# A change to a kernel

A Trainium2 kernel in Tile for eight cores. Each change is traced through the code before it is run; then its result is given, and at the end why.

## The reference

~~~python
import numpy as np
import jax
import jax.numpy as jnp
def _softmax(x, axis=-1):
    return jax.nn.softmax(x, axis=axis)
def _gelu(x):
    return jax.nn.gelu(x, approximate=True)
def _silu(x):
    return jax.nn.silu(x)
def _sigmoid(x):
    return jax.nn.sigmoid(x)
def _layernorm(x, axis=-1, eps=1e-05):
    m = jnp.mean(x, axis=axis, keepdims=True)
    v = jnp.var(x, axis=axis, keepdims=True)
    return (x - m) / jnp.sqrt(v + eps)
def _scatter_add(tgt, idx, src, axis=0):
    return tgt.at[idx].add(src)
def _segment_sum(src, seg, n):
    return jax.ops.segment_sum(src, seg, n)
kernel_name = 'mk_xattn_ffn_d1_seqx_r4_bf0003'
def setup_float32(seed: int=0):
    np.random.seed(seed)
    _w = jnp.asarray
    def _rec_inputs():
        import jax
        import jax.numpy as jnp
        _rk = jax.random.key(0)
        x = 7.22e-05 + 1 * jax.random.normal(jax.random.fold_in(_rk, 1), (32, 112, 256), jnp.float32)
        _lenS = 112 - jax.random.randint(jax.random.fold_in(_rk, 7), (32,), 0, max(1, 112 // 4) + 1, jnp.int32)
        _lenS2 = 375 - jax.random.randint(jax.random.fold_in(_rk, 8), (32,), 0, max(1, 375 // 4) + 1, jnp.int32)
        _ctx_768P = jax.random.normal(jax.random.fold_in(_rk, 11), (32, 16, 192), jnp.float32)
        _ctx_768c = jax.random.dirichlet(jax.random.fold_in(_rk, 511), 0.3 * jnp.ones((16,), jnp.float32), (32, 375))
        _ctx_768t = jnp.einsum('bsk,bkd->bsd', _ctx_768c, _ctx_768P)
        _ctx_768t = _ctx_768t * jax.lax.rsqrt(jnp.mean(jnp.square(_ctx_768t)) + 1e-12) * 0.953939
        ctx_768 = 2.09791e-05 + 1.00001 * (_ctx_768t + 0.3 * jax.random.normal(jax.random.fold_in(_rk, 611), (32, 375, 192), jnp.float32))
        return (x, ctx_768)
    x, ctx_768 = _rec_inputs()
    def _L0_xattn_setup():
        import jax, jax.numpy as jnp
        import numpy as np
        HEADS = 8
        DIM_HEAD = 64
        SCALE = DIM_HEAD ** (-0.5)
        key = jax.random.key(0)
        ks = jax.random.split(key, 7)
        b, n, m = (4, 512, 256)
        qd, cd, inner = (256, 192, HEADS * DIM_HEAD)
        s = lambda fan_in: 1.0 / np.sqrt(fan_in)
        return {'x': jax.random.normal(ks[0], (b, n, qd), jnp.float32), 'context': jax.random.normal(ks[1], (b, m, cd), jnp.float32), 'Wq': jax.random.normal(ks[2], (qd, inner), jnp.float32) * s(qd), 'Wk': jax.random.normal(ks[3], (cd, inner), jnp.float32) * s(cd), 'Wv': jax.random.normal(ks[4], (cd, inner), jnp.float32) * s(cd), 'Wout': jax.random.normal(ks[5], (inner, qd), jnp.float32) * s(inner), 'bout': jax.random.normal(ks[6], (qd,), jnp.float32) * 0.01}
    _L0_xattn_all = _L0_xattn_setup()
    _L0_xattn_in = {k: v for k, v in _L0_xattn_all.items() if k in ('Wq', 'Wk', 'Wv', 'Wout', 'bout')}
    del _L0_xattn_all
    def _L0_ffn_setup():
        import jax, jax.numpy as jnp
        import numpy as np
        B, S, D = (2, 512, 256)
        H = 512
        E = 8
        K = 2
        HS = 512 * 1
        SCALE = 1.0 / float(np.sqrt(D))
        key = jax.random.key(0)
        ks = jax.random.split(key, 9)
        init = 0.02
        return {'x': jax.random.normal(ks[0], (B, S, D), dtype=jnp.float32), 'Wr': jax.random.normal(ks[1], (D, E), dtype=jnp.float32) * init, 'rb': jnp.zeros((E,), dtype=jnp.float32), 'W1': jax.random.normal(ks[2], (E, D, H), dtype=jnp.float32) * init, 'W2': jax.random.normal(ks[3], (E, H, D), dtype=jnp.float32) * init, 'W3': jax.random.normal(ks[4], (E, D, H), dtype=jnp.float32) * init, 'Ws1': jax.random.normal(ks[5], (D, HS), dtype=jnp.float32) * init, 'Ws2': jax.random.normal(ks[6], (HS, D), dtype=jnp.float32) * init, 'Ws3': jax.random.normal(ks[7], (D, HS), dtype=jnp.float32) * init}
    _L0_ffn_all = _L0_ffn_setup()
    _L0_ffn_in = {k: v for k, v in _L0_ffn_all.items() if k in ('Wr', 'rb', 'W1', 'W2', 'W3', 'Ws1', 'Ws2', 'Ws3')}
    del _L0_ffn_all
    return {'x': x, 'ctx_768': ctx_768, 'L0_xattn_Wq': _L0_xattn_in['Wq'], 'L0_xattn_Wk': _L0_xattn_in['Wk'], 'L0_xattn_Wv': _L0_xattn_in['Wv'], 'L0_xattn_Wout': _L0_xattn_in['Wout'], 'L0_xattn_bout': _L0_xattn_in['bout'], 'L0_ffn_Wr': _L0_ffn_in['Wr'], 'L0_ffn_rb': _L0_ffn_in['rb'], 'L0_ffn_W1': _L0_ffn_in['W1'], 'L0_ffn_W2': _L0_ffn_in['W2'], 'L0_ffn_W3': _L0_ffn_in['W3'], 'L0_ffn_Ws1': _L0_ffn_in['Ws1'], 'L0_ffn_Ws2': _L0_ffn_in['Ws2'], 'L0_ffn_Ws3': _L0_ffn_in['Ws3']}
def reference_float32(x, ctx_768, L0_xattn_Wq, L0_xattn_Wk, L0_xattn_Wv, L0_xattn_Wout, L0_xattn_bout, L0_ffn_Wr, L0_ffn_rb, L0_ffn_W1, L0_ffn_W2, L0_ffn_W3, L0_ffn_Ws1, L0_ffn_Ws2, L0_ffn_Ws3):
    import jax
    import jax.numpy as jnp
    def _L0_xattn_ref(x, context, Wq, Wk, Wv, Wout, bout):
        import jax, jax.numpy as jnp
        import numpy as np
        HEADS = 8
        DIM_HEAD = 64
        SCALE = DIM_HEAD ** (-0.5)
        b, n, _ = x.shape
        m = context.shape[1]
        q = (x @ Wq).reshape(b, n, HEADS, DIM_HEAD)
        k = (context @ Wk).reshape(b, m, HEADS, DIM_HEAD)
        v = (context @ Wv).reshape(b, m, HEADS, DIM_HEAD)
        sim = jnp.einsum('bihd,bjhd->bhij', q, k) * SCALE
        attn = jax.nn.softmax(sim, axis=-1)
        out = jnp.einsum('bhij,bjhd->bihd', attn, v).reshape(b, n, HEADS * DIM_HEAD)
        return out @ Wout + bout
    def _L0_ffn_ref(x, Wr, rb, W1, W2, W3, Ws1, Ws2, Ws3):
        import jax, jax.numpy as jnp
        import numpy as np
        B, S, D = (2, 512, 256)
        H = 512
        E = 8
        K = 2
        HS = 512 * 1
        SCALE = 1.0 / float(np.sqrt(D))
        logits = jnp.einsum('bsd,de->bse', x, Wr) * SCALE
        _, idx = jax.lax.top_k(logits + rb, K)
        gathered = jnp.take_along_axis(logits, idx, axis=-1)
        w = jax.nn.softmax(gathered, axis=-1)
        w_full = jnp.sum(jax.nn.one_hot(idx, E, dtype=x.dtype) * w[..., None], axis=-2)
        h = jnp.einsum('bsd,edh->bseh', x, W1) * jax.nn.silu(jnp.einsum('bsd,edh->bseh', x, W3))
        expert_out = jnp.einsum('bseh,ehd->bsed', h, W2)
        out = jnp.einsum('bsed,bse->bsd', expert_out, w_full)
        hs = jnp.einsum('bsd,dh->bsh', x, Ws1) * jax.nn.silu(jnp.einsum('bsd,dh->bsh', x, Ws3))
        out = out + jnp.einsum('bsh,hd->bsd', hs, Ws2)
        return out
    x = x + _L0_xattn_ref(_layernorm(x, axis=-1), ctx_768, L0_xattn_Wq, L0_xattn_Wk, L0_xattn_Wv, L0_xattn_Wout, L0_xattn_bout)
    x = x + _L0_ffn_ref(_layernorm(x, axis=-1), L0_ffn_Wr, L0_ffn_rb, L0_ffn_W1, L0_ffn_W2, L0_ffn_W3, L0_ffn_Ws1, L0_ffn_Ws2, L0_ffn_Ws3)
    return x
_drawn_inputs = setup_float32
def setup_float32(seed=0):
    import zlib
    import numpy as np
    out = dict(_drawn_inputs(seed))
    spreads = {'L0_ffn_rb': (0.0, 0.472)}
    factors = {'L0_xattn_bout': 6.182,
     'L0_ffn_Wr': 8.0,
     'L0_ffn_W1': 3.823,
     'L0_ffn_W2': 3.824,
     'L0_ffn_W3': 3.868,
     'L0_ffn_Ws1': 2.677,
     'L0_ffn_Ws3': 2.714}
    for name, (base, spread) in spreads.items():
        noise = np.random.default_rng([zlib.crc32(name.encode()), seed]).standard_normal(out[name].shape)
        drawn = base * np.exp(spread * noise) if base else spread * noise
        out[name] = jnp.asarray(drawn.astype(out[name].dtype))
    for name, factor in factors.items():
        out[name] = (out[name] * factor).astype(out[name].dtype)
    return out
def setup_inputs():
    return {k: jnp.asarray(v).astype(jnp.bfloat16) for k, v in setup_float32(0).items()}
def reference(**inputs):
    out = reference_float32(**{k: v.astype(jnp.float32) for k, v in inputs.items()})
    return jax.tree.map(lambda v: v.astype(jnp.bfloat16), out)
~~~

## The kernel

This version passes the check below. Parts that the changes do not touch are left out, as marked.

~~~python
import concourse.bass as bass
import concourse.tile as tile
from concourse import mybir
from concourse import replica_groups as rg
from concourse import dve_ops
from concourse.masks import make_identity, make_upper_triangular
BF = mybir.dt.bfloat16
F32 = mybir.dt.float32
HF = mybir.dt.float16
ACT = mybir.ActivationFunctionType
ALU = mybir.AluOpType
AX = mybir.AxisListType
NB, T, D, S, C, H, DH = 4, 112, 256, 375, 192, 8, 64
J = 125
TOK = NB * T
E, HID = 8, 512
HT = 2 * T
BIG = 3.0e38
NMIN = 32
ETS = mybir.EngineType
GENG = [ETS.PE, ETS.Activation, ETS.DVE, ETS.Pool]
SHARD = ("core_a", "core_b", "hbm")
def input_shard_spec():
    return {"x": (SHARD, None, None), "ctx_768": (SHARD, None, None)}
def kernel(tc, ins, outs):
    nc = tc.nc
    x_in, ctx_in = ins["x"], ins["ctx_768"]
    out = outs[0]
    with tc.sbuf_pool(name="const", bufs=1) as cp, tc.sbuf_pool(name="work", bufs=3) as wp:
        x = cp.tile([T, NB, D], BF, name="x")
        ctx = cp.tile([J, NB, 3, C], BF, name="ctx")
        wq = cp.tile([128, 2, 512], BF, name="wq")
        wk = cp.tile([96, 2, 512], BF, name="wk")
        wv = cp.tile([96, 2, 512], BF, name="wv")
        wo = cp.tile([128, 4, D], BF, name="wo")
        cr = ctx_in[:, :, :].rearrange("b (p r) c -> p b r c", r=3)
        nc.sync.dma_start(out=ctx[:, 0:1], in_=cr[:, 0:1])
        nc.scalar.dma_start(out=x[:], in_=x_in[:, :, :].rearrange("b t d -> t b d"))
        nc.sync.dma_start(out=wk[:], in_=ins["L0_xattn_Wk"][:, :].rearrange("(k p) n -> p k n", p=96))
        nc.scalar.dma_start(out=wq[:], in_=ins["L0_xattn_Wq"][:, :].rearrange("(k p) n -> p k n", p=128))
        nc.sync.dma_start(out=wv[:], in_=ins["L0_xattn_Wv"][:, :].rearrange("(k p) n -> p k n", p=96))
        nc.sync.dma_start(out=ctx[:, 1:4], in_=cr[:, 1:4])
        bout = cp.tile([T, D], BF, name="bout")
        rb = cp.tile([T, E], BF, name="rb")
        wr = cp.tile([128, 2, E], BF, name="wr")
        nc.sync.dma_start(out=bout[:], in_=ins["L0_xattn_bout"][:].unsqueeze(0).to_broadcast([T, D]))
        nc.sync.dma_start(out=rb[:], in_=ins["L0_ffn_rb"][:].unsqueeze(0).to_broadcast([T, E]))
        nc.sync.dma_start(out=wr[:], in_=ins["L0_ffn_Wr"][:, :].rearrange("(k p) n -> p k n", p=128))
        nc.sync.dma_start(out=wo[:], in_=ins["L0_xattn_Wout"][:, :].rearrange("(k p) n -> p k n", p=128))
        ident = cp.tile([128, 128], BF, name="ident")
        w1 = cp.tile([128, 9, 2, HID], BF, name="w1")
        w3 = cp.tile([128, 9, 2, HID], BF, name="w3")
        w2 = cp.tile([128, 9, 4, D], BF, name="w2")
        nc.sync.dma_start(out=w1[:, 8], in_=ins["L0_ffn_Ws1"][:, :].rearrange("(k p) n -> p k n", p=128))
        nc.sync.dma_start(out=w3[:, 8], in_=ins["L0_ffn_Ws3"][:, :].rearrange("(k p) n -> p k n", p=128))
        nc.sync.dma_start(out=w2[:, 8], in_=ins["L0_ffn_Ws2"][:, :].rearrange("(k p) n -> p k n", p=128))
        for e in range(E):
            nc.sync.dma_start(out=w1[:, e], in_=ins["L0_ffn_W1"][e, :, :].rearrange("(k p) n -> p k n", p=128))
            nc.sync.dma_start(out=w3[:, e], in_=ins["L0_ffn_W3"][e, :, :].rearrange("(k p) n -> p k n", p=128))
            nc.sync.dma_start(out=w2[:, e], in_=ins["L0_ffn_W2"][e, :, :].rearrange("(k p) n -> p k n", p=128))
        idh = cp.tile([128, 128], HF, name="idh")
        mhalf = cp.tile([T, NB], F32, name="mhalf")
        qT = cp.tile([128, 4, TOK], HF, name="qT")
        kT = cp.tile([128, 4, NB, S], HF, name="kT")
        v = cp.tile([J, NB, 3, H, DH + 1], HF, name="v")
        ctxT = cp.tile([96, NB, 2, 3, J], BF, name="ctxT")
        xb = cp.tile([T, NB, D], F32, name="xb")
        oT = cp.tile([128, NB, 4, T], HF, name="oT")
        x1 = cp.tile([T, NB, D], F32, name="x1")
        xnT = cp.tile([128, 2, TOK], HF, name="xnT")
        x2T = cp.tile([128, 2, TOK], HF, name="x2T")
        mv = cp.tile([T, 2, NB, 2], F32, name="mv")
        rz = cp.tile([T, NB, 2, 4], F32, name="rz")
        rs = cp.tile([T, 2, NB], F32, name="rs")
        def ln_stats(src, i, b):
            st = wp.tile([T, 6], F32, name="bnst")
            nc.vector.bn_stats(out=st[:], in_=src)
            nc.vector.bn_aggr(out=mv[:, i, b, :], in_=st[:])
        def ln_rstd(i, lo, hi):
            nc.vector.tensor_scalar(out=rs[:, i, lo:hi], in0=mv[:, i, lo:hi, 1], scalar1=1e-5, scalar2=None, op0=ALU.add)
            nc.gpsimd.tensor_tensor(out=rs[:, i, lo:hi], in0=rs[:, i, lo:hi], in1=mhalf[:, 0:hi - lo], op=ALU.pow)
        def ln_apply(dst, src, i, b):
            nc.vector.tensor_scalar(out=dst, in0=src, scalar1=mv[:, i, b, 0:1], scalar2=rs[:, i, b:b + 1], op0=ALU.subtract, op1=ALU.mult)
        xn = cp.tile([T, NB, D], HF, name="xn")
        x2 = cp.tile([128, NB, D], HF, name="x2")
        yT = [cp.tile([128, 2, 704], BF, name=f"yT{i}") for i in range(2)]
        mine = cp.tile([T, NB, D], BF, name="mine")
        every = cp.tile([T, NB, 8, D], BF, name="every")
        orr = out[:, :, :].rearrange("(r b) t d -> t b r d", r=8)
        zz = cp.tile([128, 512], BF, name="zz")
        lt = cp.tile([T, T], BF, name="lt")
        ones = cp.tile([T, 128], BF, name="ones")
        iota1 = cp.tile([128, 256], BF, name="iota1")
        iota8 = cp.tile([T, E], F32, name="iota8")
        slots = cp.tile([T, 2 * HT], HF, name="slots")
        exs = [cp.tile([J, 3, 2, 4, 128], BF, name=f"ex{i}") for i in range(2)]
        class Half:
            pass
        ybuf = [cp.tile([128, 2, 256], BF, name=f"ye{i}") for i in range(5)]
        hs = []
        for i in range(2):
            q = Half()
            q.i, q.b0, q.t0 = i, 2 * i, i * HT
            q.rkm = cp.tile([128, 2, E], F32, name=f"rkm{i}")
# ... lines 105 to 110 left out
        A, B = hs
        with tc.psum_pool(name="ps", bufs=4) as pp:
            def consts():
                for t in exs:
                    nc.gpsimd.memset(t[:, :, :, :, T:128], 0.0)
                nc.gpsimd.memset(v[:, :, :, :, DH:DH + 1], 1.0)
                nc.gpsimd.tensor_tensor(out=xb[:], in0=x[:], in1=bout[:].unsqueeze(1).to_broadcast([T, NB, D]), op=ALU.add)
                nc.gpsimd.memset(x2[96:128], 0.0)
                nc.gpsimd.memset(ones[:], 1.0)
                make_upper_triangular(nc, lt[:], val=1.0, diag=False)
                nc.gpsimd.iota(iota1[:], pattern=[[1, 256]], base=1, channel_multiplier=0, allow_small_or_imprecise_dtypes=True)
                nc.gpsimd.iota(iota8[:], pattern=[[1, E]], base=0, channel_multiplier=0, allow_small_or_imprecise_dtypes=True)
                nc.gpsimd.iota(slots[:], pattern=[[1, 2 * HT]], base=0, channel_multiplier=0, allow_small_or_imprecise_dtypes=True)
                for q in hs:
                    nc.gpsimd.memset(q.rkm[:], 0.0)
                for t in ybuf:
                    nc.gpsimd.memset(t[:], 0.0)
            def load_ctx(b, eng="v"):
                pt = pp.tile([96, 2, 3, 128], BF, name="mm")
                for r in range(3):
                    for k in range(2):
                        nc.tensor.transpose(pt[:, k, r, 0:J], ctx[:, b, r, k * 96:(k + 1) * 96], ident[:J, :J])
                (nc.scalar.copy if eng == "a" else nc.vector.tensor_copy)(out=ctxT[:, b], in_=pt[:, :, :, 0:J])
            def kproj(b, m, eng):
                pk = pp.tile([128, S], F32, name="mm")
                for k in range(2):
                    nc.tensor.matmul(pk[:], wk[:, k, m * 128:(m + 1) * 128], ctxT[:, b, k].rearrange("p r j -> p (r j)"), start=k == 0, stop=k == 1)
                if eng == "a":
                    nc.scalar.copy(out=kT[:, m, b, :], in_=pk[:])
                else:
                    nc.vector.tensor_copy(out=kT[:, m, b, :], in_=pk[:])
            def vproj(b, r, eng):
                pv = pp.tile([J, 512], F32, name="mm")
                for k in range(2):
                    nc.tensor.matmul(pv[:], ctxT[:, b, k, r, :], wv[:, k, :], start=k == 0, stop=k == 1)
                src = pv[:].rearrange("p (h d) -> p h d", h=H)
                if eng == "a":
                    nc.scalar.copy(out=v[:, b, r, :, 0:DH], in_=src)
                else:
                    nc.vector.tensor_copy(out=v[:, b, r, :, 0:DH], in_=src)
            def qtrans(h):
                pt = pp.tile([128, 2, HT], HF, name="mm")
                for b in range(2):
                    for k in range(2):
                        nc.tensor.transpose(pt[:, k, b * T:(b + 1) * T], xn[:, 2 * h + b, k * 128:(k + 1) * 128], idh[:T, :T])
                nc.vector.tensor_copy(out=xnT[:, :, h * HT:(h + 1) * HT], in_=pt[:])
            def qproj(h, m, eng):
                hs_ = slice(h * HT, (h + 1) * HT)
                pq = pp.tile([128, HT], F32, name="mm")
                for k in range(2):
                    nc.tensor.matmul(pq[:], wq[:, k, m * 128:(m + 1) * 128], xnT[:, k, hs_], start=k == 0, stop=k == 1)
                (nc.scalar.copy if eng == "a" else nc.vector.tensor_copy)(out=qT[:, m, hs_], in_=pq[:])
            def scores(b, r):
                ex = exs[b % 2]
                if 1:
                    s = pp.tile([J, 2, 512], F32, name="s", bufs=2)
                    for m in range(4):
                        for g in range(2):
                            nc.tensor.matmul(s[:, g, m * T:(m + 1) * T], kT[g * 64:(g + 1) * 64, m, b, r * J:(r + 1) * J],
                                             qT[g * 64:(g + 1) * 64, m, b * T:(b + 1) * T], start=True, stop=True)
                    nc.scalar.activation(out=ex[:, r, :, :, 0:T], in_=s[:, :, 0:4 * T].rearrange("p g (m t) -> p g m t", m=4), func=ACT.Exp, scale=0.125)
            def av(b):
                ex = exs[b % 2]
                pos_[b] = []
                for g in range(2):
                    po = pp.tile([128, 4, 128], F32, name="mm")
                    for m in range(4):
                        for r in range(3):
                            nc.tensor.matmul(po[:, m, 0:DH + 1], ex[:, r, g, m, :], v[:, b, r, 2 * m + g, :], start=r == 0, stop=r == 2)
                    pos_[b].append(po)
            def norm(b):
                o = wp.tile([T, 4, 2, DH], HF, name="o", bufs=2)
                for g, po in enumerate(pos_[b]):
                    nc.vector.reciprocal(out=rz[:, b, g], in_=po[0:T, :, DH])
                for g, po in enumerate(pos_[b]):
                    nc.vector.tensor_tensor(out=o[:, :, g], in0=po[0:T, :, 0:DH], in1=rz[:, b, g].unsqueeze(2).to_broadcast([T, 4, DH]), op=ALU.mult)
                os_[b] = o
            def otrans(b, eng="v"):
                pt = pp.tile([128, 4, T], HF, name="mm")
                for m in range(4):
                    nc.tensor.transpose(pt[:, m, :], os_[b][:, m].rearrange("p g d -> p (g d)"), idh[:T, :T])
                (nc.scalar.copy if eng == "a" else nc.vector.tensor_copy)(out=oT[:, b], in_=pt[:])
            os_, pos_ = {}, {}
            def oproj(b):
                px = pp.tile([T, D], F32, name="mm")
                for m in range(4):
                    nc.tensor.matmul(px[:], oT[:, b, m, :], wo[:, m, :], start=m == 0, stop=m == 3)
                nc.vector.tensor_tensor(out=x1[:, b, :], in0=px[:], in1=xb[:, b, :], op=ALU.add)
            def stats2(b, fill=iter(())):
                st = wp.tile([T, 6], F32, name="bnst")
                nc.vector.bn_stats(out=st[:], in_=x1[:, b, :])
                next(fill, None)
                nc.vector.bn_aggr(out=mv[:, 1, b, :], in_=st[:])
                next(fill, None)
                ln_rstd(1, b, b + 1)
                for _ in fill:
                    pass
            def ln2(b):
                ln_apply(x2[0:T, b, :], x1[:, b, :], 1, b)
            def x2t(b, eng="v"):
                pt = pp.tile([128, 2, T], HF, name="mm")
                for k in range(2):
                    nc.tensor.transpose(pt[:, k, :], x2[0:T, b, k * 128:(k + 1) * 128], idh[:T, :T])
                (nc.scalar.copy if eng == "a" else nc.vector.tensor_copy)(out=x2T[:, :, b * T:(b + 1) * T], in_=pt[:])
            def ptile(shape, dt=F32):
                return pp.tile(shape, dt, name="mm")
            def safe1(q):
                z = rz[:, q.b0:q.b0 + 2].rearrange("p b g m -> p (b g m)")
                q.cok = wp.tile([T, 2, 16], BF, name="cok", bufs=1)
                nc.gpsimd.tensor_scalar(out=q.cok[:, 0], in0=z, scalar1=1e-30, scalar2=None, op0=ALU.is_ge)
                nc.gpsimd.tensor_scalar(out=q.cok[:, 1], in0=z, scalar1=1e20, scalar2=None, op0=ALU.is_le)
            def safe2(q):
                pc = ptile([1, 32])
                nc.tensor.matmul(pc[:], ones[:, 0:1], q.cok[:].rearrange("p k z -> p (k z)"), start=True, stop=True)
                q.cnt = wp.tile([1, 1], mybir.dt.int32, name="cnt")
                with nc.allow_low_precision(reason="a count up to 3584"):
                    nc.vector.tensor_reduce(out=q.cnt[:], in_=pc[:], axis=AX.X, op=ALU.add)
            def guard(q):
                _, vals = nc.values_load_multi_w_load_instructions(q.cnt[:], engines=GENG, min_val=0, max_val=32 * T,
                                                                   skip_runtime_bounds_check_because="a sum of 32 x 112 zeros and ones")
                with tc.If(vals[0] < 32 * T, preferred_fallthrough_block=False):
                    for b in (q.b0, q.b0 + 1):
                        exact(b)
                    if q.i:
                        w = wp.tile([1, 1], F32, name="f")
                        nc.scalar.activation(out=w[:], in_=x1[0:1, 0, 0:1], func=ACT.Silu)
            def exact(b):
                p, pn = (mine[:, 2 * i:2 * i + 2, :].rearrange("p b d -> p (b d)")[:, 0:S] for i in range(2))
                pT = yT[1][0:J, 0, 0:3 * T].rearrange("p (r t) -> p r t", r=3)
                of = yT[1][:, 1, 0:4 * T].rearrange("p (m t) -> p m t", m=4)
                for m in range(4):
                    for g in range(2):
                        gs = slice(g * 64, (g + 1) * 64)
                        ps = ptile([T, S])
                        nc.tensor.matmul(ps[:], qT[gs, m, b * T:(b + 1) * T], kT[gs, m, b, :], start=True, stop=True)
                        f = wp.tile([T, 4], F32, name="f")
# ... lines 247 to 266 left out
            def route1(q):
                q.pl = ptile([T, 2, E])
                for b in range(2):
                    for k in range(2):
                        nc.tensor.matmul(q.pl[:, b, :], x2T[:, k, q.t0 + b * T:q.t0 + (b + 1) * T], wr[:, k, :], start=k == 0, stop=k == 1)
                sel = wp.tile([T, 2, E], F32, name="sel")
                lg = wp.tile([T, 2, E], F32, name="lg", bufs=1)
                yield
                nc.vector.scalar_tensor_tensor(out=sel[:], in0=q.pl[:], scalar=0.0625, in1=rb[:].unsqueeze(1).to_broadcast([T, 2, E]), op0=ALU.mult, op1=ALU.add)
                yield
                nc.scalar.copy(out=lg[:], in_=q.pl[:])
                mx = wp.tile([T, 2, 8], F32, name="mx")
                ix = wp.tile([T, 2, 8], mybir.dt.uint32, name="ix")
                yield
                for b in range(2):
                    nc.vector.max(out=mx[:, b], in_=sel[:, b])
                yield
                for b in range(2):
                    nc.vector.max_index(out=ix[:, b], in_max=mx[:, b], in_values=sel[:, b])
                yield
                idx = wp.tile([T, 2, 2], F32, name="idx")
                nc.vector.tensor_copy(out=idx[:].rearrange("p k b -> p b k"), in_=ix[:, :, 0:2])
                yield
                G = wp.tile([T, 2, 4, E], BF, name="G")
                q.G = G
                i8 = iota8[:].unsqueeze(1).to_broadcast([T, 4, E])
                ib = idx[:].rearrange("p k b -> p (k b)").unsqueeze(2).to_broadcast([T, 4, E])
                nc.vector.tensor_tensor(out=G[:, 0], in0=i8, in1=ib, op=ALU.is_equal)
                nc.vector.tensor_tensor(out=G[:, 1], in0=i8, in1=ib, op=ALU.is_gt)
                yield
                q.M = wp.tile([T, 2, 2, E], BF, name="M")
                nc.vector.tensor_tensor(out=q.M[:], in0=G[:, :, 0:2], in1=G[:, :, 2:4], op=ALU.add)
                df = wp.tile([T, 2, E], F32, name="df")
                t2 = wp.tile([T, 2, E], F32, name="t2")
                dl = q.dl = wp.tile([T, 2], F32, name="dl")
                nc.vector.tensor_tensor(out=df[:], in0=G[:, 0, 0:2], in1=G[:, 0, 2:4], op=ALU.subtract)
                yield
                nc.vector.tensor_tensor(out=t2[:], in0=df[:], in1=lg[:], op=ALU.mult)
                yield
                nc.vector.tensor_reduce(out=dl[:], in_=t2[:], axis=AX.X, op=ALU.add)
            def route2(q):
                M = q.M
                rk = ptile([128, 4, 2 * E])
                q.rk = rk
                cn = rk[:, 2, :].rearrange("p (s e) -> p s e", s=2)
                for b in range(2):
                    nc.tensor.matmul(cn, ones[:], M[:, :, b, :], start=b == 0, stop=b == 1)
                nc.tensor.matmul(rk[0:T, 0, 0:E], lt[:], M[:, 0, 0, :], start=True, stop=True)
                nc.tensor.matmul(rk[0:T, 0, E:2 * E], lt[:], M[:, 0, 1, :], start=True, stop=False)
                nc.tensor.matmul(rk[0:T, 0, E:2 * E], ones[:, 0:T], M[:, 0, 0, :], start=False, stop=True)
                yield
                ci = wp.tile([1, 2, E], mybir.dt.int32, name="ci")
                nc.vector.tensor_scalar(out=ci[:, 0], in0=rk[0:1, 2, 0:E], scalar1=float(NMIN), scalar2=None, op0=ALU.max)
                nc.vector.tensor_copy(out=ci[:, 1], in_=rk[0:1, 2, E:2 * E])
                q.ci = ci
                yield
                nc.vector.scalar_tensor_tensor(out=q.rkm[0:T], in0=rk[0:T, 0, :].rearrange("p (b e) -> p b e", b=2), scalar=1.0, in1=M[:, 0], op0=ALU.add, op1=ALU.mult)
                q.pos = wp.tile([T, 2, E], F32, name="pos")
                offc = wp.tile([T, E], F32, name="offc")
                nc.vector.tensor_copy(out=offc[:], in_=rk[0:T, 2, E:2 * E])
                yield
                nc.vector.tensor_tensor(out=q.pos[:], in0=rk[0:T, 0, :].rearrange("p (b e) -> p b e", b=2), in1=offc[:].unsqueeze(1).to_broadcast([T, 2, E]), op=ALU.add)
            def route3(q):
                th = wp.tile([T, 2], F32, name="th")
                nc.scalar.activation(out=th[:], in_=q.dl[:], func=ACT.Tanh, scale=0.03125)
                q.w = wp.tile([T, 2, 2], F32, name="w")
                for k, sg in ((0, 1.0), (1, -1.0)):
                    nc.gpsimd.tensor_scalar(out=q.w[:, k], in0=th[:], scalar1=sg, scalar2=1.0, op0=ALU.mult, op1=ALU.add)
            def late_regs(q):
                _, v4 = nc.values_load_multi_w_load_instructions(q.ci[:, 1, 4:8], engines=[ETS.DVE], min_val=0, max_val=2 * HT,
                                                                 skip_runtime_bounds_check_because="a prefix sum of counts of 448 slots")
                q.offv = {4 + i: v4[i] for i in range(1, 4)}
            def regs(q, engs):
                why = "a count of tokens, at least NMIN, or a prefix sum of counts of 448 slots"
                for e in engs:
                    if e == ETS.Pool:
                        _, q.off = nc.values_load_multi_w_load_instructions(q.ci[:, 1], engines=[e], min_val=0, max_val=2 * HT, skip_runtime_bounds_check_because=why)
                    else:
                        _, q.ns[e] = nc.values_load_multi_w_load_instructions(q.ci[:, 0], engines=[e], min_val=NMIN, max_val=HT, skip_runtime_bounds_check_because=why)
            def shapes(q, h, engs):
                r = slice(h, h + 4)
                for e in engs:
                    ns = q.ns[e][r]
                    if e == ETS.PE:
                        nc.tensor.move_shape(q.sp[r], [[(1, n)] for n in ns])
                    elif e == ETS.DVE:
                        nc.vector.move_shape(q.sv[r], [[(1, n)] for n in ns])
                        nc.vector.move_shape(q.sw[r], [[(1, n), (256, 2)] for n in ns])
                    else:
                        nc.scalar.move_shape(q.sa[r], [[(1, n), (256, 2)] for n in ns])
            def places(q):
                pk = wp.tile([T, 2, 2, E], F32, name="pk")
                nc.vector.tensor_tensor(out=pk[:], in0=q.G[:, 0].rearrange("p (k b) e -> p k b e", k=2),
                                        in1=q.pos[:].unsqueeze(1).to_broadcast([T, 2, 2, E]), op=ALU.mult)
                pkr = wp.tile([T, 2, 2], F32, name="pkr")
                nc.vector.tensor_reduce(out=pkr[:].rearrange("p k b -> p (k b)"), in_=pk[:].rearrange("p k b e -> p (k b) e"), axis=AX.X, op=ALU.add)
                yield
                oh = wp.tile([T, 2, 2, 2 * HT], HF, name="oh", bufs=2)
                q.PT = wp.tile([T, 4, HT], HF, name="PT", bufs=2)
# ... lines 366 to 377 left out
            def shared_up(q, pr, defer=False, pool=False):
                if pr == 0:
                    q.hTs = wp.tile([128, 4, 256], BF, name="hTs", bufs=2)
                hT = q.hTs
                if 1:
                    pt = pp.tile([128, 2, 2, 256], F32, name="s", bufs=2)
# ... lines 384 to 388 left out
                    sl = wp.tile([128, 2, 256], BF, name="sl")
# ... lines 390 to 397 left out
            def shared_down(q, b):
                hT = q.hTs
                if 1:
                    py = ptile([T, D])
                    for m in range(4):
                        nc.tensor.matmul(py[:], hT[:, m, b * T:(b + 1) * T], w2[:, 8, m, :], start=m == 0, stop=m == 3)
                    nc.vector.tensor_tensor(out=x1[:, q.b0 + b, :], in0=py[:], in1=x1[:, q.b0 + b, :], op=ALU.add)
            st = {}
            def pick(q, e):
                sv = q.sv[e]
                P = wp.tile([128, 2, 256], BF, name="P", bufs=4)
                st[q.i, e] = P
                for b in range(2):
                    nc.vector.tensor_scalar(out=P[:, b, 0:HT].shape_from_register(sv), in0=iota1[:, 0:HT].shape_from_register(sv),
                                            scalar1=q.rkm[:, b, e:e + 1], scalar2=None, op0=ALU.is_equal)
            def gather(q, e):
                sp, sa = q.sp[e], q.sa[e]
                P = st[q.i, e]
                g = ptile([128, 2, 256])
                for c in range(2):
                    for b in range(2):
                        nc.tensor.matmul(g[:, c, 0:HT].shape_from_register(sp), x2[:, q.b0 + b, c * 128:(c + 1) * 128], P[:, b, 0:HT].shape_from_register(sp),
                                         start=b == 0, stop=b == 1)
                xg = wp.tile([128, 2, 256], BF, name="xg", bufs=5)
                nc.scalar.activation(out=xg[:, :, 0:HT].shape_from_register(sa), in_=g[:, :, 0:HT].shape_from_register(sa), func=ACT.Copy)
                st[q.i, e] = [xg, None]
            def up(q, e, pr):
                sp, sa, sw = q.sp[e], q.sa[e], q.sw[e]
                xg = st[q.i, e][0]
                if pr == 0:
                    st[q.i, e][1] = wp.tile([128, 4, 256], BF, name="hT", bufs=4)
                hT = st[q.i, e][1]
                pt = pp.tile([128, 2, 2, 256], F32, name="s", bufs=2)
# ... lines 431 to 436 left out
                sl = wp.tile([128, 2, 256], BF, name="sl")
# ... lines 438 to 440 left out
            def down(q, e):
# ... lines 442 to 453 left out
                if e in q.offv:
                    nc.vector.tensor_copy(out=yT[q.i][:, :, bass.ds(q.offv[e], HT)], in_=ye[:, :, 0:HT])
                else:
                    nc.gpsimd.tensor_copy(out=yT[q.i][:, :, bass.ds(q.off[e], HT)], in_=ye[:, :, 0:HT])
            def combine(q, cc):
                ys = wp.tile([T, 4, D], BF, name="ys", bufs=1)
                for h in range(2):
                    pt = None if q.i else ptile([T, 2, D], BF)
                    for c in range(2 * h, 2 * h + 2):
                        if q.i:
                            pt = pp.tile([T, 1, D], BF, name="s", bufs=2) if h else ptile([T, 1, D], BF)
                        for k in range(2):
                            nc.tensor.transpose(pt[:, 0 if q.i else c % 2, k * 128:(k + 1) * 128], yT[q.i][:, k, c * T:(c + 1) * T], ident[:])
                        if q.i:
                            (nc.vector.tensor_copy if c % 2 else nc.scalar.copy)(out=ys[:, c], in_=pt[:, 0])
                    if not q.i:
                        (nc.vector.tensor_copy if h else nc.scalar.copy)(out=ys[:, 2 * h:2 * h + 2], in_=pt[:])
                    yield
                for b in range(2):
# ... lines 473 to 478 left out
            def send(cc, bs, queues):
                n = 4
                for arm in tc.SwitchCoreId([ETS.Pool] + list(dict.fromkeys(e for e, _ in queues))):
# ... lines 482 to 486 left out
                    if rank == 0:
                        for g, (_, queue) in enumerate(queues):
                            for b in bs:
                                rs_ = slice(n * g, n * g + n)
                                cc.wait_inc(cc.sems[2 * b + g], sum(bin(m).count("1") for m in masks[rs_]), acquire=[every[:, b, rs_]])
                                queue.dma_start(out=orr[:, b, rs_], in_=every[:, b, rs_])
            def warm(n, cols=512, tag="mm"):
                pd = pp.tile([128, 512] if tag == "mm" else [128, 1024], F32, name=tag, bufs=4 if tag == "mm" else 2)
                for _ in range(n):
                    nc.tensor.matmul(pd[:, 0:cols], zz[:, 0:128], zz[:, 0:cols], start=True, stop=True)
            def attention():
                make_identity(nc, ident[:])
                nc.gpsimd.memset(mhalf[:], -0.5)
                nc.vector.memset(zz[:], 0.0)
                nc.vector.tensor_copy(out=idh[:], in_=ident[:])
                warm(5)
                load_ctx(0)
                warm(2)
                for b in range(2):
                    ln_stats(x[:, b, :], 0, b)
                ln_rstd(0, 0, 2)
                for m in range(4):
                    kproj(0, m, "a")
                ln_stats(x[:, 2, :], 0, 2)
                for b in range(2):
                    ln_apply(xn[:, b, :], x[:, b, :], 0, b)
                vproj(0, 0, "a")
                qtrans(0)
                ln_stats(x[:, 3, :], 0, 3)
                ln_rstd(0, 2, NB)
                consts()
                vproj(0, 1, "a")
                for m in range(4):
                    qproj(0, m, "a" if m % 2 else "v")
                load_ctx(1)
                scores(0, 0)
                scores(0, 1)
                vproj(0, 2, "v")
                for b in range(2, NB):
                    ln_apply(xn[:, b, :], x[:, b, :], 0, b)
                ra = route1(A)
                def ra1(k):
                    for _ in range(k):
                        next(ra, None)
                for b in range(3):
                    kproj(b + 1, 0, "v")
                    if b == 2:
                        safe2(A)
                    if b:
                        ln2(b - 1)
                    kproj(b + 1, 1, "a")
                    if b == 0:
                        scores(0, 2)
                    kproj(b + 1, 2, "v")
                    if b == 2:
                        av(b)
                        norm(b)
                        x2t(b - 1, "a")
                        kproj(b + 1, 3, "a")
                        guard(A)
                        ra1(2)
                        otrans(b)
                        ra1(1)
                    else:
                        kproj(b + 1, 3, "a")
                    if b == 1:
                        av(b)
                        norm(b)
                        x2t(b - 1, "a")
                    if b < 2:
                        load_ctx(b + 2)
                    if b == 0:
                        qtrans(1)
                        av(0)
                        norm(0)
                    scores(b + 1, 0)
                    scores(b + 1, 1)
                    if b == 0:
                        qproj(1, 0, "v")
                    if b == 1:
                        otrans(b)
                    vproj(b + 1, 0, "v" if b else "a")
                    if b == 2:
                        ra1(3)
                    if b == 0:
                        otrans(b)
                    if b == 1:
                        safe1(A)
                    if b == 0:
                        qproj(1, 1, "v")
                    vproj(b + 1, 1, "a")
                    if b == 2:
                        ra1(2)
                    oproj(b)
                    if b == 0:
                        qproj(1, 2, "v")
                    if b == 2:
                        vproj(b + 1, 2, "a")
                        scores(b + 1, 2)
                        rank = route2(A)
                        next(rank)
                        stats2(b, rank)
                        regs(A, [ETS.DVE, ETS.Pool])
                        shapes(A, 0, [ETS.DVE])
                        A.rest = ra
                    else:
                        stats2(b)
                        vproj(b + 1, 2, "a")
                        scores(b + 1, 2)
                    if b == 0:
                        qproj(1, 3, "v")
            def ffn(cc):
                rb_ = route1(B)
                def rb1(k):
                    for _ in range(k):
                        next(rb_, None)
                tw = wp.tile([1, 1], F32, name="f")
                nc.scalar.activation(out=tw[:], in_=x1[0:1, 0, 0:1], func=ACT.Silu)
                regs(A, [ETS.Activation])
                shapes(A, 0, [ETS.Activation])
                mul0 = shared_up(A, 0, True)
                av(3)
                norm(3)
                shared_up(A, 1, pool=True)
                regs(A, [ETS.PE])
                shapes(A, 0, [ETS.PE])
                pick(A, 0)
                ln2(2)
                otrans(3)
                gather(A, 0)
                x2t(2, "a")
                safe1(B)
                pick(A, 1)
# ... lines 620 to 628 left out
                def go_up(i, pr):
                    if i < n:
                        q, e = items[i]
                        shared_up(q, pr, pool=pr == 1) if e < 0 else up(q, e, pr)
                def go_pick(i):
                    if i < n and items[i][1] >= 0:
                        pick(*items[i])
                def go_gather(i):
                    if i < n and items[i][1] >= 0:
                        gather(*items[i])
                def go_down(i):
                    if i >= 0:
                        q, e = items[i]
                        if e < 0:
                            shared_down(q, 0)
                        else:
                            down(q, e)
                def nx(g, k=1):
                    return lambda: [next(g, None) for _ in range(k)]
                AL = [ETS.DVE, ETS.Activation, ETS.PE]
# ... lines 649 to 655 left out
                def run(table, i):
                    for f in table.get(i, ()):
                        f()
# ... lines 659 to 679 left out
~~~

## The check

Each version is built for the chip and then run in the instruction-level simulator with its race detector on. The run must end, and the outputs must be finite and agree with the reference within bounds. A version can fail by a data race, a semaphore race, a deadlock, NaN or inf, wrong values, a read of memory that it has not written, or a refusal by the build. The simulator fills memory that was never written with NaN and refuses most reads of bytes that still belong to an earlier tile. Tile gives a tile its slot at its first write; tiles of one tag take their slots in the order in which the code first writes them, while other ready work may be reordered; a deadlock over slots is found when the kernel is built. The race detector takes semaphore waits and drains, with what follows from them, as order. Queue order serves between TensorE's matmuls and transposes, except in the row-tile case below; on another engine it does not order a compute instruction's write after an earlier compute instruction's read, whatever the distance. It also counts as data races, when nothing orders them, two engines on one PSUM bank and 32-partition quadrant, reads included; two matmuls from different row tiles of one tiling mode into one bank and quadrant; and two Pool instructions in which different Q7 cores both read or both write the same 16 partitions, the cores being counted from each operand's start partition. A wait on an engine's compute instruction covers its earlier compute instructions. Most reads of SBUF or PSUM bytes last written under another tensor's name are refused, padding included.

## Change 1, to the kernel above

~~~diff
--- before.py
+++ after.py
@@ -30,16 +30,23 @@
         x = cp.tile([T, NB, D], BF, name="x")
         ctx = cp.tile([J, NB, 3, C], BF, name="ctx")
         wq = cp.tile([128, 2, 512], BF, name="wq")
-        wk = cp.tile([96, 2, 512], BF, name="wk")
-        wv = cp.tile([96, 2, 512], BF, name="wv")
+        wk = cp.tile([128, 512], BF, name="wk")
+        wk2 = cp.tile([128, 512], BF, name="wk2")
+        wv = cp.tile([128, 512], BF, name="wv")
+        wv2 = cp.tile([128, 512], BF, name="wv2")
         wo = cp.tile([128, 4, D], BF, name="wo")
         cr = ctx_in[:, :, :].rearrange("b (p r) c -> p b r c", r=3)
         nc.sync.dma_start(out=ctx[:, 0:1], in_=cr[:, 0:1])
-        nc.scalar.dma_start(out=x[:], in_=x_in[:, :, :].rearrange("b t d -> t b d"))
-        nc.sync.dma_start(out=wk[:], in_=ins["L0_xattn_Wk"][:, :].rearrange("(k p) n -> p k n", p=96))
+        xr = x_in[:, :, :].rearrange("b t d -> t b d")
+        nc.scalar.dma_start(out=x[:, 0:2], in_=xr[:, 0:2])
+        nc.sync.dma_start(out=wk[:], in_=ins["L0_xattn_Wk"][0:128, :])
+        nc.scalar.dma_start(out=wk2[0:64], in_=ins["L0_xattn_Wk"][128:C, :])
+        nc.sync.dma_start(out=wv[:], in_=ins["L0_xattn_Wv"][0:128, :])
+        nc.sync.dma_start(out=wv2[0:64], in_=ins["L0_xattn_Wv"][128:C, :])
         nc.scalar.dma_start(out=wq[:], in_=ins["L0_xattn_Wq"][:, :].rearrange("(k p) n -> p k n", p=128))
-        nc.sync.dma_start(out=wv[:], in_=ins["L0_xattn_Wv"][:, :].rearrange("(k p) n -> p k n", p=96))
-        nc.sync.dma_start(out=ctx[:, 1:4], in_=cr[:, 1:4])
+        nc.sync.dma_start(out=ctx[:, 1:2], in_=cr[:, 1:2])
+        nc.scalar.dma_start(out=x[:, 2:4], in_=xr[:, 2:4])
+        nc.sync.dma_start(out=ctx[:, 2:4], in_=cr[:, 2:4])
         bout = cp.tile([T, D], BF, name="bout")
         rb = cp.tile([T, E], BF, name="rb")
         wr = cp.tile([128, 2, E], BF, name="wr")
@@ -63,7 +70,7 @@
         qT = cp.tile([128, 4, TOK], HF, name="qT")
         kT = cp.tile([128, 4, NB, S], HF, name="kT")
         v = cp.tile([J, NB, 3, H, DH + 1], HF, name="v")
-        ctxT = cp.tile([96, NB, 2, 3, J], BF, name="ctxT")
+        ctxT = cp.tile([128, NB, 2, 3, J], BF, name="ctxT")
         xb = cp.tile([T, NB, D], F32, name="xb")
         oT = cp.tile([128, NB, 4, T], HF, name="oT")
         x1 = cp.tile([T, NB, D], F32, name="x1")
@@ -125,29 +132,62 @@
                     nc.gpsimd.memset(q.rkm[:], 0.0)
                 for t in ybuf:
                     nc.gpsimd.memset(t[:], 0.0)
+                for b in range(2, NB):
+                    dup_ctx(b, nc.gpsimd)
             def load_ctx(b, eng="v"):
-                pt = pp.tile([96, 2, 3, 128], BF, name="mm")
+                pt = pp.tile([128, 2, 3, 128], BF, name="mm")
                 for r in range(3):
-                    for k in range(2):
-                        nc.tensor.transpose(pt[:, k, r, 0:J], ctx[:, b, r, k * 96:(k + 1) * 96], ident[:J, :J])
-                (nc.scalar.copy if eng == "a" else nc.vector.tensor_copy)(out=ctxT[:, b], in_=pt[:, :, :, 0:J])
-            def kproj(b, m, eng):
-                pk = pp.tile([128, S], F32, name="mm")
-                for k in range(2):
-                    nc.tensor.matmul(pk[:], wk[:, k, m * 128:(m + 1) * 128], ctxT[:, b, k].rearrange("p r j -> p (r j)"), start=k == 0, stop=k == 1)
-                if eng == "a":
-                    nc.scalar.copy(out=kT[:, m, b, :], in_=pk[:])
+                    nc.tensor.transpose(pt[:, 0, r, 0:J], ctx[:, b, r, 0:128], ident[:J, :J])
+                for r in range(3):
+                    nc.tensor.transpose(pt[:, 1, r, 0:J], ctxd(b)[:, r], ident[:J, :J])
+                evac(eng, ctxT[:, b], pt[:, :, :, 0:J])
+            def evac(eng, out, in_):
+                (nc.scalar.copy if eng == "a" else nc.vector.tensor_copy)(out=out, in_=in_)
+            def ctxd(b):
+                return yT[b % 2][0:J, 0, 0:384].rearrange("p (r c) -> p r c", r=3)
+            def dup_ctx(b, eng):
+                eng.tensor_copy(out=ctxd(b).rearrange("p r (g c) -> p r g c", g=2), in_=ctx[:, b, :, 128:C].unsqueeze(2).to_broadcast([J, 3, 2, 64]))
+            def kbanks(b):
+                banks[b, 0] = [pp.tile([128, S], F32, name="mm") for _ in range(4)]
+            def vbanks(b, tag="mm"):
+                if tag == "mm":
+                    banks[b, 1] = [pp.tile([J, 512], F32, name="mm") for _ in range(4)]
                 else:
-                    nc.vector.tensor_copy(out=kT[:, m, b, :], in_=pk[:])
-            def vproj(b, r, eng):
-                pv = pp.tile([J, 512], F32, name="mm")
-                for k in range(2):
-                    nc.tensor.matmul(pv[:], ctxT[:, b, k, r, :], wv[:, k, :], start=k == 0, stop=k == 1)
-                src = pv[:].rearrange("p (h d) -> p h d", h=H)
-                if eng == "a":
-                    nc.scalar.copy(out=v[:, b, r, :, 0:DH], in_=src)
-                else:
-                    nc.vector.tensor_copy(out=v[:, b, r, :, 0:DH], in_=src)
+                    banks[b, 1] = [t[:, g] for t in [pp.tile([J, 2, 512], F32, name="s", bufs=2) for _ in range(2)] for g in range(2)]
+            def k128(b, m, eng=None):
+                first = eng is None
+                nc.tensor.matmul(banks[b, 0][m][:, 0:S], wk[:, m * 128:(m + 1) * 128], ctxT[:, b, 0].rearrange("p r j -> p (r j)"), start=first, stop=not first)
+                if eng:
+                    evac(eng, kT[:, m, b, :], banks[b, 0][m][:, 0:S])
+            def k64(b, engs=None):
+                first = engs is None
+                for i in range(2):
+                    for g in range(2):
+                        m, gs = 2 * i + g, slice(g * 64, (g + 1) * 64)
+                        nc.tensor.matmul(banks[b, 0][m][:, 0:S], wk2[gs, m * 128:(m + 1) * 128], ctxT[gs, b, 1].rearrange("p r j -> p (r j)"), start=first, stop=not first)
+                    for m in (2 * i, 2 * i + 1):
+                        if engs:
+                            evac(engs[m], kT[:, m, b, :], banks[b, 0][m][:, 0:S])
+            def vpart(i):
+                return (i, 0, 512) if i < 2 else (2, (i - 2) * 256, 256)
+            def vevac(b, i, eng):
+                r, c0, n = vpart(i)
+                evac(eng, v[:, b, r, c0 // DH:(c0 + n) // DH, 0:DH], banks[b, 1][i][:, 0:n].rearrange("p (h d) -> p h d", d=DH))
+            def v128(b, i, eng=None):
+                r, c0, n = vpart(i)
+                first = eng is None
+                nc.tensor.matmul(banks[b, 1][i][:, 0:n], ctxT[:, b, 0, r, :], wv[:, c0:c0 + n], start=first, stop=not first)
+                if eng:
+                    vevac(b, i, eng)
+            def v64(b, engs=None):
+                first = engs is None
+                for i in range(4):
+                    r, c0, n = vpart(i)
+                    gs = slice((i % 2) * 64, (i % 2) * 64 + 64)
+                    nc.tensor.matmul(banks[b, 1][i][:, 0:n], ctxT[gs, b, 1, r, :], wv2[gs, c0:c0 + n], start=first, stop=not first)
+                if engs:
+                    for i in range(4):
+                        vevac(b, i, engs[i])
             def qtrans(h):
                 pt = pp.tile([128, 2, HT], HF, name="mm")
                 for b in range(2):
@@ -190,7 +230,7 @@
                 for m in range(4):
                     nc.tensor.transpose(pt[:, m, :], os_[b][:, m].rearrange("p g d -> p (g d)"), idh[:T, :T])
                 (nc.scalar.copy if eng == "a" else nc.vector.tensor_copy)(out=oT[:, b], in_=pt[:])
-            os_, pos_ = {}, {}
+            os_, pos_, banks = {}, {}, {}
             def oproj(b):
                 px = pp.tile([T, D], F32, name="mm")
                 for m in range(4):
@@ -500,89 +540,88 @@
                 nc.vector.memset(zz[:], 0.0)
                 nc.vector.tensor_copy(out=idh[:], in_=ident[:])
                 warm(5)
+                dup_ctx(0, nc.vector)
                 load_ctx(0)
+                for w in (wk2, wv2):
+                    nc.scalar.copy(out=w[64:128], in_=w[0:64])
                 warm(2)
                 for b in range(2):
                     ln_stats(x[:, b, :], 0, b)
                 ln_rstd(0, 0, 2)
+                dup_ctx(1, nc.gpsimd)
+                kbanks(0)
+                vbanks(0, "s")
                 for m in range(4):
-                    kproj(0, m, "a")
-                ln_stats(x[:, 2, :], 0, 2)
+                    k128(0, m)
+                for i in range(4):
+                    v128(0, i)
+                k64(0, "aaaa")
+                v64(0, "avvv")
                 for b in range(2):
                     ln_apply(xn[:, b, :], x[:, b, :], 0, b)
-                vproj(0, 0, "a")
                 qtrans(0)
-                ln_stats(x[:, 3, :], 0, 3)
+                for b in range(2, NB):
+                    ln_stats(x[:, b, :], 0, b)
                 ln_rstd(0, 2, NB)
                 consts()
-                vproj(0, 1, "a")
+                load_ctx(1)
                 for m in range(4):
                     qproj(0, m, "a" if m % 2 else "v")
-                load_ctx(1)
                 scores(0, 0)
                 scores(0, 1)
-                vproj(0, 2, "v")
                 for b in range(2, NB):
                     ln_apply(xn[:, b, :], x[:, b, :], 0, b)
                 ra = route1(A)
                 def ra1(k):
                     for _ in range(k):
                         next(ra, None)
+                scores(0, 2)
+                kbanks(1)
+                k64(1)
                 for b in range(3):
-                    kproj(b + 1, 0, "v")
+                    n = b + 1
+                    for m in range(4):
+                        k128(n, m, "va"[m % 2])
+                        if m == 0 and b:
+                            ln2(b - 1)
                     if b == 2:
                         safe2(A)
+                    av(b)
+                    norm(b)
                     if b:
-                        ln2(b - 1)
-                    kproj(b + 1, 1, "a")
-                    if b == 0:
-                        scores(0, 2)
-                    kproj(b + 1, 2, "v")
+                        x2t(b - 1, "a")
                     if b == 2:
-                        av(b)
-                        norm(b)
-                        x2t(b - 1, "a")
-                        kproj(b + 1, 3, "a")
                         guard(A)
                         ra1(2)
                         otrans(b)
                         ra1(1)
-                    else:
-                        kproj(b + 1, 3, "a")
-                    if b == 1:
-                        av(b)
-                        norm(b)
-                        x2t(b - 1, "a")
                     if b < 2:
                         load_ctx(b + 2)
                     if b == 0:
                         qtrans(1)
-                        av(0)
-                        norm(0)
-                    scores(b + 1, 0)
-                    scores(b + 1, 1)
-                    if b == 0:
-                        qproj(1, 0, "v")
-                    if b == 1:
-                        otrans(b)
-                    vproj(b + 1, 0, "v" if b else "a")
+                    scores(n, 0)
+                    scores(n, 1)
+                    vbanks(n)
+                    v64(n)
+                    v128(n, 0, "v")
+                    v128(n, 1, "a")
+                    v128(n, 2, "v")
+                    v128(n, 3, "a")
                     if b == 2:
-                        ra1(3)
-                    if b == 0:
+                        ra1(5)
+                    else:
                         otrans(b)
                     if b == 1:
                         safe1(A)
                     if b == 0:
+                        qproj(1, 0, "v")
                         qproj(1, 1, "v")
-                    vproj(b + 1, 1, "a")
-                    if b == 2:
-                        ra1(2)
                     oproj(b)
                     if b == 0:
                         qproj(1, 2, "v")
+                        qproj(1, 3, "v")
                     if b == 2:
-                        vproj(b + 1, 2, "a")
-                        scores(b + 1, 2)
+                        scores(n, 2)
                         rank = route2(A)
                         next(rank)
                         stats2(b, rank)
@@ -591,10 +630,9 @@
                         A.rest = ra
                     else:
                         stats2(b)
-                        vproj(b + 1, 2, "a")
-                        scores(b + 1, 2)
-                    if b == 0:
-                        qproj(1, 3, "v")
+                        scores(n, 2)
+                        kbanks(n + 1)
+                        k64(n + 1)
             def ffn(cc):
                 rb_ = route1(B)
                 def rb1(k):
~~~

### Trace

1. Hunk list.
 - Hunk 1: `wk` and `wv` become `[128, 512]`, and `wk2`/`wv2` (128 x 512) are new. x is loaded in two halves, the loads of `ctx[:, 1:4]` are split, and the `wk2`/`wv2` loads fill partitions 0:64.
 - Hunk 2: `ctxT` grows from 96 to 128 partitions.
 - Hunk 3: `consts` ends with `dup_ctx(2)` and `dup_ctx(3)` on gpsimd. `load_ctx` transposes channels 0:128 directly and channels 128:192 through `ctxd(b)`, a view of `yT[b % 2]`. K and V projections become `k128`/`k64` and `v128`/`v64` over tables of banks with tags "mm" and "s".
 - Hunk 4: the `banks` dict.
 - Hunk 5: the order in `attention` changes: `dup_ctx(0)` and `dup_ctx(1)`, then `consts()`, then `load_ctx(1)`, and the loop over b.
 - Hunk 6: the tail of trip b issues `kbanks(n + 1)` and `k64(n + 1)`.

2. SBUF sizes. Before, `wk` took 2 x 512 x 2 = 2048 B per partition. Now `wk` plus `wk2` take 1024 + 1024 B. The V weights are the same and `ctxT` keeps its bytes per partition, so there is no growth.

3. Who writes `wk2[64:128]`? The DMA fills `wk2[0:64]`, and `nc.scalar.copy(out=w[64:128], in_=w[0:64])` fills the rest for both weights before `k64(0, "aaaa")` and `v64(0, "avvv")`. The copy has one input and both starts are quadrant starts. Every byte that `wk2[gs, ...]` reads is written under its own name.

4. Shapes of the duplicate. `ctx[:, b, :, 128:C]` is [125, 3, 64], and `unsqueeze(2)` with the broadcast gives [125, 3, 2, 64]. The output view of 384 columns as 3 x 2 x 64 agrees, and 384 fits the 704 columns of `yT`. Transposing `ctxd(b)[:, r]`, [125, 128], puts channels 128..191 on partitions 0:64 and again on 64:128. For `ctxT[gs, b, 1]` that is the right layout, provided `ctxd(b)` still holds batch b.

5. Row tiles. In `k64`, g=0 reads rows 0:64 and writes banks 0 and 2, and g=1 reads rows 64:128 and writes banks 1 and 3. In `v64` bank i takes row tile i % 2. Do two row tiles of one mode meet in one bank and quadrant? No: each bank sees one 64-row tile, and the other writer is a matmul over all 128 rows, which is another tiling mode.

6. Accumulation. For b=0 `k128(0, m)` has `eng` None, so start=True and stop=False; `k64` with engines has start=False and stop=True. For n=1..3 `k64(n)` starts and `k128(n, m, ...)` stops. Each group has its own bank: a "mm" tile is one bank, and the "s" form takes `t[:, g]`, each 512 fp32 = 2 KiB. The Trainium skill's PSUM page says a first_mm matmul clears the bits of the whole bank in its quadrants; no other group is open in these banks. `vpart` gives (0,0,512), (1,0,512), (2,0,256), (2,256,256), which covers r=0..2 and all eight heads.

7. Slots. PSUM holds 4 "mm" banks and 2 "s" tiles of two banks, 8 in all. `kbanks(1)` takes all four "mm" slots in `k64(1)`; trip 0 then opens with the four `k128(1, m, ...)`, each followed by its evacuation, before `av(0)` needs a slot. In trip 2 `safe2(A)` comes after the four evacuations. `vbanks(n)` is filled by `v64(n)` and evacuated by the next four calls with no other "mm" tile between. The tail of trips 0 and 1 issues `k64(n + 1)` and trip 2 issues none, so there is no `banks[4, 0]`. The tile `q.pl` is read by the second and third steps of `ra1` before `vbanks(3)`. No slot waits for an instruction that follows its waiter on PE.

8. Lifetime of `ctxd`. The view is `yT[b % 2][0:J, 0, 0:384]`, so batches 0 and 2 share `yT[0]` and batches 1 and 3 share `yT[1]`, at the same bytes. The sequence in `attention`, as written:
 - `dup_ctx(0, nc.vector)` writes `yT[0]` with batch 0.
 - `load_ctx(0)` reads `yT[0]`. Batch 0 is correct.
 - `dup_ctx(1, nc.gpsimd)` writes `yT[1]` with batch 1.
 - `consts()` runs its last loop, `for b in range(2, NB): dup_ctx(b, nc.gpsimd)`: b=2 writes `yT[0]`, b=3 writes `yT[1]`.
 - `load_ctx(1)` reads `ctxd(1)`, which is `yT[1]`.

9. Is there a read of batch 1's copy between `dup_ctx(1)` and `dup_ctx(3)`? The calls between are `kbanks(0)`, `vbanks(0, "s")`, `k128`, `v128`, `k64(0)`, `v64(0)`, `ln_apply`, `qtrans(0)`, `ln_stats` and `ln_rstd`, and inside `consts()` the memsets, the add into `xb`, `make_upper_triangular`, the iotas and `dup_ctx(2)`. None reads `yT`. So batch 3's channels 128:192 overwrite batch 1's before `nc.tensor.transpose(pt[:, 1, r, 0:J], ctxd(b)[:, r], ...)` for b=1.

10. Can the scheduler save it by moving the transpose earlier? Tile follows the dependencies in the traced order: the transpose of `load_ctx(1)` comes after the write of `dup_ctx(3)`, a read after a write of the same bytes, so it waits for that write. The result is the same on every schedule: `ctxT[:, 1, 1]` holds batch 3's channels 128..191. There is no race, since everything is ordered, and the bytes are finite and last written under the name `yT`.

11. Consequence. Batch 1 of each core gets K and V made of channels 0..127 of its own context and 64 of 192 channels of batch 3's context. The contexts are drawn independently by batch, so K and V have about a third of their energy from the wrong source. The softmax weights, the attention output, x1, and then the top-2 routing of that batch change. That is a quarter of the tokens.

12. The other batches. `load_ctx(2)` in trip 0 reads `yT[0]` with batch 2 (the last writer is `dup_ctx(2)`), correct. `load_ctx(3)` in trip 1 reads `yT[1]` with batch 3, correct. `exact` writes `yT[1]` only in `guard(A)` in trip 2, after both. Later writes of `yT` in `down` are ordered after these reads; parts of `combine` and of `down` are left out, but nothing printed there concerns batch 1's context.

13. Engines. The gpsimd duplicates read and write SBUF only, all starting at partition 0. The evacuations from PSUM use ScalarE or VectorE. A `PT`-like accumulation or a NaN source is not added: all new bytes read are written first.

14. Weighing. Projections, banks, slots and row tiles close. The one fault is certain: `dup_ctx(3)` in `consts()` replaces batch 1's copy before `load_ctx(1)` reads it, in ordered accesses. The forecast is finite outputs for which batch 1 of every core differs from the reference by more than the bounds.

Verdict before the run: it gives wrong values (chance of passing: 3 in 100).

### Result

The version gave wrong values.

~~~text
AssertionError: relative error 3.003237e-01 > 2e-2
assert 0.30032372683297387 < 0.02
~~~

## Trying a fix

Steps 8 to 10 found it: the relative error 3.003237e-01 against 2e-2 is batch 1's K and V built from `yT[1]` after `dup_ctx(3)`. A repair must trace `load_ctx(1)` before `consts()`; swapping them keeps both duplicates on Pool and needs no new buffer.

~~~diff
--- before.py
+++ after.py
@@ -564,6 +564,6 @@
                     ln_stats(x[:, b, :], 0, b)
                 ln_rstd(0, 2, NB)
+                load_ctx(1)
                 consts()
-                load_ctx(1)
                 for m in range(4):
                     qproj(0, m, "a" if m % 2 else "v")
~~~

The transposes of batch 1 now follow only `dup_ctx(1)`, and `dup_ctx(3)` waits for them as a write after a read. The order of TensorE calls and of "mm" tiles is unchanged, and Pool's wait closes no cycle, since `dup_ctx(1)` and both `ln_rstd` calls come before it. Batches 2 and 3 keep their copies. What remains is a second fault behind the wrong values, such as a race in the mixed 64-row and 128-row groups; that seems unlikely. Chance of passing: 88 in 100.

The patched version passed the check.

The run confirms the swap, which cures the fault and adds no order beyond what the shared buffer needs. It was not run on a chip. `dup_ctx(3)` on Pool now waits for batch 1's transposes. The cause's "must trace `load_ctx(1)` before `consts()`" is too strong: `dup_ctx(3)` alone has to follow those transposes, so moving that duplicate out of `consts()` to a place after `load_ctx(1)` would also do. No other printed place needs mending.

## Why change 1 failed

The deciding rule is in the code: a buffer shared by b % 2 must be read before its next fill, in program order. Tile keeps that order, so a chip would compute the same wrong values (not run). Before the change `load_ctx(b)` transposed straight from `ctx[:, b, r, ...]`, which is indexed by batch and never refilled, so `consts()` could stand before `load_ctx(1)`.

The trace in hindsight. Steps 8 and 9 decided it: the order `dup_ctx(1)`, `consts()`, `load_ctx(1)` against `yT[b % 2]`. Step 10 made it certain on every schedule, and the result agrees: wrong values, no race or unwritten read reported.

Step 12 rests in part on left-out lines: "`exact` writes `yT[1]` only in `guard(A)` in trip 2" holds for the printed `attention`, but `guard` has an `if q.i:` branch, which serves B, and parts of `ffn` and of `exact` are not printed. The doubts about slots and row tiles that steps 5 to 7 closed are settled for the simulator: the patched version keeps those lines and passes, so the second fault that the forecast allowed for did not show.

To carry over. When a change borrows a set of n buffers indexed by b % n as scratch (n is 2 here), list fills and reads per index in program order and check that each batch's read comes before the fill for b + n, including fills inside a helper such as `consts()`.
